# A change to a kernel

A Trainium2 kernel in raw Bass. Each change is traced through the code before it is run; then its result is given, and at the end why.

## The inputs

The reference program's inputs, by name, type and shape:

~~~text
L0_attn_x: float32 [2, 512, 256]
L0_attn_in_proj_w: float32 [10272, 256]
L0_attn_conv_w: float32 [6144, 1, 4]
L0_attn_conv_b: float32 [6144]
L0_attn_dt_bias: float32 [32]
L0_attn_A_log: float32 [32]
L0_attn_D: float32 [32]
L0_attn_norm_w: float32 [4096]
L0_attn_out_proj_w: float32 [256, 4096]
L0_ffn_expert_bias: float32 [8]
L0_ffn_gate_w: float32 [8, 256]
L0_ffn_w1: float32 [8, 128, 256]
L0_ffn_w2: float32 [8, 256, 128]
L0_ffn_w3: float32 [8, 128, 256]
L0_ffn_sw1: float32 [128, 256]
L0_ffn_sw2: float32 [256, 128]
L0_ffn_sw3: float32 [128, 256]
L0_c: float32 [2, 256]
L0_wmod: float32 [256, 1536]
L1_attn_Wq: float32 [128, 256]
L1_attn_Wk: float32 [128, 256]
L1_attn_Wv: float32 [256, 256]
L1_attn_Wo: float32 [256, 256]
L1_ffn_w_shared1: float32 [256, 176]
L1_ffn_w_shared2: float32 [176, 256]
L1_ffn_w1: float32 [8, 256, 176]
L1_ffn_w2: float32 [8, 176, 256]
L1_ffn_w_router: float32 [256, 8]
L1_c: float32 [2, 256]
L1_wmod: float32 [256, 1536]
~~~

## The kernel

This version passes the check below. Parts that the changes do not touch are left out, as marked.

~~~python
from contextlib import ExitStack
import concourse.bass as bass
from concourse import mybir
B, S, D = 2, 512, 256
T = B * S
P = 128
KT = D // P
NT = T // P
TB = S // P
H = 32
G = 8
NG = 8
HG = H // NG
LN_EPS = 1e-5
RMS_EPS = 1e-6
E = 8
E1 = E + 1
HID1 = 176
FT = (E1, -(-E1 * HID1 // P))
# ... lines 20 to 24 left out
N = B * H
FIRST = 4
ORDER = [HG * k + m for k in list(range(0, NG, 2)) + list(range(1, NG, 2)) for m in range(HG)]
NEG = -3.0e38
CST = 3 * P + H + E * E + QG + 2 * K
C_STACK = 3 * P
C_LOWER = C_STACK + H
C_BLOCK = C_LOWER + E * E
C_IOTA = C_BLOCK + QG
# ... lines 34 to 40 stand in the diff
    with ctx:
        def sb(name, shape, dt=fp32):
            return ctx.enter_context(nc.sbuf_tensor(name, shape, dt))
        def sem(name):
            return ctx.enter_context(nc.semaphore(name))
        bank = [ctx.enter_context(nc.psum_tensor(f"bank{n}", [P, 512], fp32)) for n in range(8)]
        x_sb = sb("x_sb", [P, NT, D])
        acc = sb("acc", [P, NT, D])
        xT = sb("xT", [P, 4, S])
        hT = xT[:, :, :].rearrange("p (k c) s -> p k (c s)", k=KT)
        hTs = sb("hTs", [P, 2, KT, T], bf16)
        cst = sb("cst", [P, CST])
        ident, tri, ones = cst[:, 0:P], cst[:, P:2 * P], cst[:, 2 * P:3 * P]
        identb = sb("identb", [P, P], bf16)
        cT = sb("cT", [P, 2 * KT * B])
        sc = sb("sc", [P, 2 * KT * B])
        mods = sb("mods", [P, 2, 4, KT, B])
        gm = sb("gm", [P, 2, 2, B, D])
        small = sb("small", [P, 2 * H + E])
# ... lines 60 to 65 left out
        router = sb("router", [P, 2, KT, E])
# ... lines 67 to 69 left out
        def sb(name, shape, dt=fp32):
            return scan.enter_context(nc.sbuf_tensor(name, shape, dt))
# ... lines 72 to 81 left out
        BT = sb("BT", [P, S])
        ug = sb("ug", [P, 2, S])
# ... lines 84 to 107 stand in the diff
        ysq = sb("ysq", [P, S])
        sqa = sb("sqa", [P, 2, S])
        ssv = sb("ssv", [P, TB])
        rg = sb("rg", [P, TB])
# ... lines 112 to 118 left out
        def sb(name, shape, dt=fp32):
            return later.enter_context(nc.sbuf_tensor(name, shape, dt))
        sel = sb("sel", [PIECES * E1, sum(FT) * P], bf16)
        F1 = max(FT)
        w13 = sb("w13", [P, F1, 512])
# ... lines 124 to 135 stand in the diff
        cbT = sb("cbT", [PIECES * E1, T], bf16)
        r1 = sb("r1", [P, NT])
# ... lines 138 to 140 left out
        fth = sb("fth", [P, 2, S])
        fg = sb("fg", [P, S])
# ... lines 143 to 150 stand in the diff
        wqk = sb("wqk", [P, 2, KT, P])
        wv = sb("wv", [P, KT, D])
        wo = sb("wo", [P, KT, D])
# ... lines 154 to 189 left out
        names = ("d_cst d_x d_c d_wm0 d_wm1 d_small d_wbc d_out "
                 "modp_done gmod_done sc_done mods_done gm_done thc_done scb_done "
                 "dve_seq pool_seq act_seq xh_done tr_done hT_done hts_done "
                 "dtp_done dtz_done dta_done dcs_done dex_done cs_done csT_p csr_done d_csd e_dt "
                 "bcp_done wbs_hi wbs_done idb_done "
                 "c_proj c_raw c_step c_th c_bc c_mm c_evac c_cbm d_chn "
# ... lines 196 to 203 stand in the diff
                 "a_code a_cT a_cTc a_oh a_gat a_vw a_iota a_vwt a_oc a_oT a_mask "
                 " a_Q a_tb a_arg a_E a_PV a_O5 a_qT a_qm a_att a_attT a_attc a_out a_x").split()
        q = {n: sem(n) for n in names}
        d_wA = [sem(f"d_wA{n}") for n in range(4)]
# ... lines 208 to 213 stand in the diff
        ROOT = 12
        def rsqrt_steps(dve, out, v, tmp, step, first):
            n = first
            nc.vector.tensor_scalar(tmp[0].bitcast(i32), v.bitcast(i32), 1, None,
                                    ALU.logical_shift_right).then_inc(step, 1)
            dve.wait_ge(step, n + 1)
# ... lines 220 to 242 left out
        def _(sp):
# ... lines 244 to 254 left out
            def load_slot(s):
# ... lines 256 to 263 left out
                if s % HG == HG - 1 and (h3 := head(s - 3)):
# ... lines 265 to 268 left out
                    sp.dma_start(wB[:, k % 2], io["wob"][hid:hid + HG].rearrange("h p d -> p h d")).then_inc(d_wB[k % 2], 16)
            sp.wait_ge(q["csr_done"], 1)
            for b in range(B):
                sp.dma_start(csd[b].rearrange("h (t n) -> (h t) n", n=P), csr[:, b * P:(b + 1) * P]).then_inc(q["d_csd"], 16)
            sp.wait_ge(q["d_csd"], 16 * B)
            for s in range(N + 3):
                load_slot(s)
# ... lines 276 to 294 stand in the diff
                return store()
            sp.dma_start(wqk[:], io["wqk"]).then_inc(q["d_attn"], 16)
            sp.dma_start(wv[:], io["wv"]).then_inc(q["d_attn"], 16)
            sp.dma_start(wo[:], io["wo"]).then_inc(q["d_attn"], 16)
            for pc, ready in enumerate(("a_q0", "a_q2", "a_qp")):
                sp.wait_ge(q[ready], 1)
# ... lines 301 to 310 left out
        def _(pe):
# ... lines 312 to 323 left out
            def gates():
                for L in range(2):
                    w = (wm, wm1)[L]
                    for n, m in enumerate((2, 5)):
                        for b in range(B):
                            o = (L * 2 + n) * B + b
                            for kt in range(KT):
                                last = nc.tensor.matmul(
                                    bank[o // 2][:, (o % 2) * D:(o % 2 + 1) * D],
                                    scb[:, (L * KT + kt) * B + b, :], w[:, kt, m * D:(m + 1) * D],
                                    start=kt == 0, stop=kt == KT - 1)
# ... lines 335 to 349 stand in the diff
            pe.wait_ge(q["d_small"], 64)
            for t in range(NT):
                for kt in range(KT):
# ... lines 353 to 401 left out
            def group_slot(s):
# ... lines 403 to 416 left out
                    turn_keys(bank[7])
                if r == 3:
# ... lines 419 to 424 stand in the diff
                    n, b, hid = h0
                    w = (wAh[:, n % 4, :], wAl[:, n % 2, :])
# ... lines 427 to 429 left out
                    else:
                        pe.wait_ge(q["cv_step"], 3 * n)
                    split_product(bank[0][:, :], lambda a, kt: w[a][:, kt * P:(kt + 1) * P],
                                  lambda a, kt: hTs[:, a, kt, b * S:(b + 1) * S]).then_inc(q["px"], 1)
                if e and e[0] == 0:
                    k = e[1]
# ... lines 436 to 445 stand in the diff
                    if n:
                        pe.wait_ge(q["xdt_done"], n)
# ... lines 448 to 453 left out
                if h2:
# ... lines 455 to 461 left out
                    last.then_inc(q["py"], 1)
                if e:
                    t, k = e
                    if t == 0:
                        pe.wait_ge(q["wo_done"], HG * (k + 1))
# ... lines 467 to 476 stand in the diff
                    pe.wait_ge(q["M_done"], n + 1)
                    if n:
                        pe.wait_ge(q["yc_done"], n)
# ... lines 480 to 495 left out
                if h0:
# ... lines 497 to 499 left out
                    split_product(bank[1][:, :], lambda a, kt: w[a][:, (KT + kt) * P:(KT + kt + 1) * P],
                                  lambda a, kt: hTs[:, a, kt, b * S:(b + 1) * S]).then_inc(q["pg"], 1)
            pe.wait_ge(q["wbs_done"], 1)
            pe.wait_ge(q["hts_done"], 4)
            pe.wait_ge(q["gm_done"], 4)
            first_rows(0)
            first_rows(1)
            for gq in range(FIRST):
# ... lines 508 to 528 stand in the diff
                    f, b, par = m % nf, m // nf, m % 2
                    n = number(f, b)
                    if n > 1:
                        pe.wait_ge(q["fa_done"], n - 1)
                    pe.wait_ge(q["fw_done"], (FT[0] if L else 0) + f + 1)
# ... lines 534 to 542 left out
                def rows_out(m):
                    f, b = m % nf, m // nf
                    pe.wait_ge(q["w2_done"], (FT[0] if L else 0) + f + 1)
                    pe.wait_ge(q["fhs_done"], number(f, b) + 1)
                    for t in range(TB):
                        for a, c in ((0, 0), (0, 1), (1, 0)):
                            last = nc.tensor.matmul(bank[6 + t // 2][:, (t % 2) * D:(t % 2 + 1) * D],
# ... lines 550 to 573 stand in the diff
                        for o in (6, 7):
# ... lines 575 to 581 stand in the diff
            def heads():
                transposed_rows(2)
                pe.wait_ge(q["d_attn"], 48)
                for b in range(B):
                    pe.wait_ge(q["hT_done"], 8 + KT * (b + 1))
# ... lines 587 to 594 left out
                def tokens_first(b):
# ... lines 596 to 610 left out
                    cT_ = bank[2][:, :].bitcast(bf16)
# ... lines 612 to 700 left out
            pe.wait_ge(q["a_x"], B)
            experts(1)
        @block.scalar
# ... lines 704 to 717 stand in the diff
            act.wait_ge(q["dtz_done"], 2)
            nc.scalar.activation(dtmp[:, 1], dtmp[:, 1], ACT.Exp).then_inc(q["act_seq"], 1)
            act.wait_ge(q["act_seq"], 1)
            nc.scalar.activation(dtmp[:, 1], dtmp[:, 1], ACT.Ln, bias=1.0).then_inc(q["act_seq"], 1)
            nc.scalar.activation(small[:, H:2 * H], small[:, H:2 * H], ACT.Exp).then_inc(q["act_seq"], 1)
# ... lines 723 to 725 left out
            def group_taps(gq, m, pa):
                last = nc.scalar.activation(ub(gq, m), pa, ACT.Identity, scale=bcp[:, gq % G, m, 3:4],
                                            bias=bcp[:, gq % G, m, 4:5])
# ... lines 729 to 778 left out
            def scan_slot(s):
# ... lines 780 to 803 left out
                if h0:
# ... lines 805 to 809 left out
                    for t in range(TB):
                        last = nc.scalar.activation(rel[:, t * P:(t + 1) * P], csb[:, n % 2, t * P:(t + 1) * P], ACT.Relu,
                                                    scale=-1.0, bias=cs[:, b * TB + t, hid:hid + 1])
# ... lines 813 to 845 left out
                first_evac(gq - 1)
# ... lines 847 to 873 stand in the diff
                for f in range(nf):
                    nc.scalar.activation(w2s[:, 0, f, :], w2[:, f, :], ACT.Copy).then_inc(q["w2_hi"], 1)
                def hidden(m):
# ... lines 877 to 882 left out
                    if L == 0:
                        nc.scalar.activation(sS[:, par, :], bank[3 * par + 2][:, :], ACT.Copy).then_inc(q["fs_c"], 1)
# ... lines 885 to 887 left out
                    else:
                        nc.scalar.activation(fth[:, par, :], bank[3 * par][:, :], ACT.Tanh, scale=0.5)\
# ... lines 890 to 895 stand in the diff
            def heads():
                modulate(2, 1)
# ... lines 898 to 904 left out
                def pieces(b, between):
                    for side in range(2):
# ... lines 907 to 909 left out
                        nc.scalar.activation(kd[:, side, :], ks[:, b, :], ACT.Identity,
                                             bias=ext[:, b, side:side + 1]).then_inc(q["a_kd"], 1)
# ... lines 912 to 939 left out
                def turned(b):
# ... lines 941 to 945 left out
                for b in range(B):
                    def part(i, n):
# ... lines 948 to 993 left out
        def _(dve):
            count = [0]
            def link(ins):
                count[0] += 1
                ins.then_inc(q["dve_seq"], 1)
                dve.wait_ge(q["dve_seq"], count[0])
# ... lines 1000 to 1006 left out
            def row_stats(b0, b1):
                for t in range(b0 * TB, b1 * TB):
                    last = nc.vector.bn_stats(stats[:, t, :], x_sb[:, t, :])
                link(last)
                for t in range(b0 * TB, b1 * TB):
                    last = nc.vector.bn_aggr(mv[:, t, :], stats[:, t, :])
                link(last)
                part = slice(b0 * TB, b1 * TB)
                link(nc.vector.tensor_scalar(nwt[:, 2, part], mv[:, part, 1], LN_EPS, None, ALU.add))
            def row_roots(b0, b1):
                part = slice(b0 * TB, b1 * TB)
                rsqrt_steps(dve, rstd[:, part], nwt[:, 2, part], (nwt[:, 0, part], nwt[:, 1, part]), q["dve_seq"],
                            count[0])
                count[0] += NWT
            def normal_rows(b0, b1):
                for b in range(b0, b1):
                    for t in range(b * TB, (b + 1) * TB):
                        last = nc.vector.tensor_scalar(acc[:, t, :], x_sb[:, t, :], mv[:, t, 0:1], rstd[:, t:t + 1],
                                                       ALU.subtract, ALU.mult)
                    last.then_inc(q["xh_done"], 1)
            def normalise(b0, b1):
# ... lines 1028 to 1041 stand in the diff
                for m in (1, 3):
                    last = nc.vector.tensor_scalar(mods[:, L, m], mods[:, L, m], 1.0, None, ALU.add)
# ... lines 1044 to 1114 left out
            def group_slot(s):
# ... lines 1116 to 1123 left out
                dve.wait_ge(q["c_raw"], 2 * gq + r + 1)
                for d in (1, 2, 3):
# ... lines 1126 to 1131 stand in the diff
                    if n > 0:
                        dve.wait_ge(q[name], n)
# ... lines 1134 to 1165 left out
                            nc.vector.tensor_copy(s_of(0), bank[4][:, 0:P]).then_inc(q["rc_step"], 1)
# ... lines 1167 to 1193 left out
                if h0:
# ... lines 1195 to 1198 left out
                    nc.vector.scalar_tensor_tensor(out=xT[:, n % 4, :], in0=bank[2][:, :], scalar=1.0, in1=u[:, n % 2, :],
                                                   op0=ALU.add, op1=ALU.mult).then_inc(q["xT_done"], 1)
                root(9, 10, 11)
                if e:
                    t, k = e
                    if t == 0:
                        dve.wait_ge(q["rg_step"], ROOT * (k + 1))
# ... lines 1206 to 1215 stand in the diff
                    dve.wait_ge(step, base + k)
                t0, t1 = nwt[:, 0, 0:TB], nwt[:, 1, 0:TB]
                if k == 0:
                    dve.wait_ge(q["ssq_done"], ng + 1)
                    ins = nc.vector.tensor_scalar(ssv[:], bank[4][:, S - P:S - P + TB], 1.0 / (HG * P), 16 * RMS_EPS,
                                                  ALU.mult, ALU.add)
                elif k == 1:
                    ins = nc.vector.tensor_scalar(t0.bitcast(i32), ssv[:].bitcast(i32), 1, None,
                                                  ALU.logical_shift_right)
                elif k == 2:
                    if ng:
                        dve.wait_ge(q["oa_done"], TB * ng)
                    ins = nc.vector.tensor_scalar(rg[:].bitcast(i32), t0.bitcast(i32), -1.0, float(0x5f3759df),
                                                  ALU.mult, ALU.add)
                elif k % 3 == 0:
                    ins = nc.vector.tensor_tensor(t0, rg[:], rg[:], ALU.mult)
                elif k % 3 == 1:
                    ins = nc.vector.scalar_tensor_tensor(out=t1, in0=t0, scalar=-0.5, in1=ssv[:], op0=ALU.mult,
                                                         op1=ALU.mult)
                else:
                    ins = nc.vector.scalar_tensor_tensor(out=rg[:], in0=t1, scalar=1.5, in1=rg[:], op0=ALU.add,
                                                         op1=ALU.mult)
                ins.then_inc(step, 1)
            dve.wait_ge(q["e_dt"], 2)
            dve.wait_ge(q["bcp_done"], 1)
# ... lines 1241 to 1305 stand in the diff
                    def since(name, m):
                        if type(m) is not int or m > 0:
                            dve.wait_ge(q[name], m)
                    if L == 0:
                        dve.wait_ge(q["fs_c"], n + 1)
# ... lines 1311 to 1335 left out
                def add_experts(b):
# ... lines 1337 to 1341 left out
                    link(last)
                    part = slice(b * TB, (b + 1) * TB)
                    nc.vector.tensor_tensor(x_sb[:, part, :], x_sb[:, part, :], xo[:], ALU.add).then_inc(q["xf_done"], 1)
# ... lines 1345 to 1350 stand in the diff
            experts(0)
            if stop == 1:
                return
            def heads():
# ... lines 1355 to 1393 left out
                def choice_ends(b, part):
                    done = TK * b + 1 + 2 * (K // 8)
                    for side in range(2):
# ... lines 1397 to 1402 left out
                        else:
                            ins = nc.vector.scalar_tensor_tensor(out=code[:, side, :], in0=rk[:, side, :],
# ... lines 1405 to 1422 left out
                    nc.vector.tensor_tensor(x_sb[:, part, :], x_sb[:, part, :], xo1, ALU.add).then_inc(q["a_x"], 1)
# ... lines 1424 to 1541 left out
        def _(pool):
            count = [0]
            def link(ins):
                count[0] += 1
                ins.then_inc(q["pool_seq"], 1)
                pool.wait_ge(q["pool_seq"], count[0])
# ... lines 1548 to 1628 left out
            def heads():
# ... lines 1630 to 1633 left out
                for b in range(B):
                    def piece(m, done, out, n, qq):
                        pool.wait_ge(q[done], 4 * b + n + 1)
                        view = pvr[:, qq, :].rearrange("p (t h) -> p t h", t=TB)
                        return nc.gpsimd.tensor_tensor(view if out is None else out, view, PV[:, :, m, :, qq], ALU.subtract)
                    for n, qq in enumerate((2, 3, 0, 1)):
# ... lines 1640 to 1647 stand in the diff
            heads()
# ... lines 1649 to 1651 left out
def kernel(**inputs):
# ... lines 1653 to 1658 left out
    I, GN = H * P, G * P
    rows = a("L0_attn_in_proj_w")
# ... lines 1661 to 1663 left out
    gate = km(rows[0:I].reshape(H, P, D))
# ... lines 1665 to 1673 left out
    chn = np.concatenate([
# ... lines 1675 to 1682 left out
    lower = np.tril(np.ones((E, E), f32), -1).reshape(1, E * E)
# ... lines 1684 to 1689 left out
    sel = np.concatenate([(e[None] == np.arange(E1)[:, None]).astype(f32) for e in expert], axis=1)
    w13_0 = np.stack([km(np.concatenate([a("L0_ffn_w1"), a("L0_ffn_sw1")[None]])),
                      km(np.concatenate([a("L0_ffn_w3"), a("L0_ffn_sw3")[None]]))], axis=2).reshape(P, E1, 512)
    w2_0 = np.concatenate([a("L0_ffn_w2"), a("L0_ffn_sw2")[None]]).transpose(2, 0, 1)
# ... lines 1694 to 1696 left out
    w13_1 = in1.reshape(KT, P, FT[1], P).transpose(1, 2, 0, 3).reshape(P, FT[1], 256)
    out1 = np.concatenate([a("L1_ffn_w2"), a("L1_ffn_w_shared2")[None]]).reshape(E1 * HID1, D)
    w2_1 = np.concatenate([out1, np.zeros((pad, D), f32)]).reshape(FT[1], P, D).transpose(1, 0, 2)
    router = np.stack([a("L0_ffn_gate_w").T, a("L1_ffn_w_router")]).reshape(2, KT, P, E).transpose(2, 0, 1, 3)
    wqk = np.stack([a("L1_attn_Wq").T, a("L1_attn_Wk").T]).reshape(2, KT, P, P).transpose(2, 0, 1, 3)
# ... lines 1702 to 1708 stand in the diff
        "cT": np.stack([a("L0_c"), a("L1_c")]).reshape(2, B, KT, P).transpose(3, 0, 2, 1).reshape(P, 2 * KT * B),
        "wmod": np.stack([a("L0_wmod"), a("L1_wmod")]).reshape(2, KT, P, 6 * D).transpose(0, 2, 1, 3),
        "small": np.concatenate([a("L0_attn_dt_bias"), a("L0_attn_A_log"), a("L0_ffn_expert_bias")]),
# ... lines 1712 to 1715 left out
    io = {n: nc.dram_tensor(f"in_{n}", v.shape, mybir.dt.from_np(v.dtype), kind="ExternalInput").ap()
          for n, v in feeds.items()}
    io["out"] = nc.dram_tensor("out", (T, D), mybir.dt.float32, kind="ExternalOutput").ap()
# ... lines 1719 to 1721 left out
~~~

## The check

Each version is built for the chip and then run in the instruction-level simulator with its race detector on. The run must end, and the outputs must be finite and agree with the reference within bounds. A version can fail by a data race, a semaphore race, a deadlock, NaN or inf, wrong values, a read of memory that it has not written, or a refusal by the build. The simulator fills memory that was never written with NaN and refuses most reads of bytes that still belong to an earlier tile. The race detector takes semaphore waits and drains, with what follows from them, as order. Queue order serves between TensorE's matmuls and transposes, except in the row-tile case below; on another engine it does not order a compute instruction's write after an earlier compute instruction's read, whatever the distance. It also counts as data races, when nothing orders them, two engines on one PSUM bank and 32-partition quadrant, reads included; two matmuls from different row tiles of one tiling mode into one bank and quadrant; and two Pool instructions in which different Q7 cores both read or both write the same 16 partitions, the cores being counted from each operand's start partition. A wait on an engine's compute instruction covers its earlier compute instructions. Most reads of SBUF or PSUM bytes last written under another tensor's name are refused, padding included.

## Change 1, to the kernel above

~~~diff
--- before.py
+++ after.py
@@ -34,7 +34,7 @@
 CH = 8
 PIECES = 3
 def build_block(nc, io, stop=None):
-    fp32, bf16, i32 = mybir.dt.float32, mybir.dt.bfloat16, mybir.dt.int32
+    fp32, bf16, i32, u16 = mybir.dt.float32, mybir.dt.bfloat16, mybir.dt.int32, mybir.dt.uint16
     ALU = mybir.AluOpType
     ACT = mybir.ActivationFunctionType
     ctx = ExitStack()
@@ -84,24 +84,24 @@
         wA = sb("wA", [P, 4, 512])
         wAh = wA[:, :, :].bitcast(bf16).rearrange("p a (n c) -> p a n c", c=2)[:, :, :, 1]
         wAl = sb("wAl", [P, 2, 512], bf16)
-        wB = sb("wB", [P, 2, HG, D])
-        chn = sb("chn", [P, H, CH])
         u = sb("u", [P, 2, S])
         thx = sb("thx", [P, 2, S])
         thg = sb("thg", [P, S])
-        gs = sb("gs", [P, 4, S])
         rel = sb("rel", [P, S])
-        scb = gs[:, 0:2, :].rearrange("p a (b n) -> p (a b) n", n=P)
         Em = sb("Em", [P, 2, S - P])
         Mm = sb("Mm", [P, 2, S])
+        xbuf = sb("xbuf", [P, 2 * S + 6 * (S - P)])
+        gs = sb("gs", [P, 4, S])
+        yv = sb("yv", [P, 2, S])
+        chn = sb("chn", [P, H, CH])
+        wB = sb("wB", [P, 2, HG, D])
+        scb = gs[:, 0:2, :].rearrange("p a (b n) -> p (a b) n", n=P)
         dtmp = Mm[:, :, :].rearrange("p a (b t h) -> p (a b) t h", t=NT, h=H)
         csq = dtmp[:, 0].rearrange("p t h -> p (t h)")
         csr = dtmp[:, 1].rearrange("p t h -> p (t h)")
-        xbuf = sb("xbuf", [P, 2 * S + 6 * (S - P)])
         Xdt = xbuf[:, 0:2 * S].rearrange("p (a n) -> p a n", a=2)
         Xw, CE, St = (xbuf[:, 2 * S + 2 * m * (S - P):2 * S + 2 * (m + 1) * (S - P)].rearrange("p (a n) -> p a n", a=2)
                       for m in range(3))
-        yv = sb("yv", [P, 2, S])
         def ub(gq, m):
             return (yv if gq < FIRST and gq % 2 else ug)[:, m, :]
         yb = sb("yb", [P, 8, S])
@@ -124,12 +124,10 @@
         w13s = sb("w13s", [P, 2, F1, 512], bf16)
         w2 = sb("w2", [P, F1, D])
         w2s = sb("w2s", [P, 2, F1, D], bf16)
-        selw = w2[0:PIECES * E1, :, :].rearrange("p f d -> p (f d)")[:, 0:sum(FT) * P]
         pr = sb("pr", [P, NT, E])
         prb = sb("prb", [P, NT, E])
-        rank = sb("rank", [P, NT, E])
-        cmpa = sb("cmpa", [P, NT, E, E])
-        cmpb = sb("cmpb", [P, NT, E, E])
+        best = sb("best", [P, NT, 8])
+        rest = sb("rest", [P, NT, E])
         comb = sb("comb", [P, NT, E1])
         cpt = sb("cpt", [P, NT, E1])
         cpb = sb("cpb", [P, NT, PIECES, E1], bf16)
@@ -143,8 +141,8 @@
         hf = sb("hf", [P, 3, S])
         hfh = hf[:, :, :].bitcast(bf16).rearrange("p f (n c) -> p f n c", c=2)[:, :, :, 1]
         hfl = sb("hfl", [P, 3, S], bf16)
+        zerob = sb("zerob", [P, P + S], bf16)
         xo = sb("xo", [P, TB, D])
-        zerob = sb("zerob", [P, P + S], bf16)
         later.close()
         def sb(name, shape, dt=fp32):
             return ctx.enter_context(nc.sbuf_tensor(name, shape, dt))
@@ -196,8 +194,8 @@
                  "wsplit wo_done px raw_done tr_x xdt_done pg thg_done gs_done e_done rel_done L_done "
                  "M_done c0_done cv_step thx_done xT_done xw_done ce_done ps rc_step py yc_done "
                  "yb_done ysq_done sq_add ssq_done out_done rg_step oa_done "
-                 "x1_done "
-                 "d_sel d_w13 d_w2 d_attn sel_done zb_done "
+                 ""
+                 "d_sel d_w13 d_w2 d_attn zb_done "
                  "rt_p rt_act rt_dve cp_done cpT_p cbT_done fw_hi fw_done "
                  "fu fs_c fa_done fth_done fh_done fhs_done w2_hi w2_done fout fg_done xf_done "
                  "a_qk a_v a_qkc a_q0 a_q1 a_q2 a_qp d_qst a_sel tk0 tk1 a_e8 a_ext a_kd a_kT a_pvs a_p0 a_p1 a_p2 a_pv "
@@ -208,6 +206,7 @@
         d_wB = [sem(f"d_wB{n}") for n in range(2)]
         d_cb = [sem(f"d_cb{n}") for n in range(2)]
         QB, VB = (0, 1, 3, 4), (2, 5)
+        DRAIN = (6, 7, 5, 2)
         GB = (0, 4)
         block = ctx.enter_context(nc.Block())
         NWT = 11
@@ -276,19 +275,20 @@
             def experts_load(L):
                 n = FT[L]
                 if L == 0:
-                    sp.wait_ge(q["x1_done"], 1)
+                    sp.wait_ge(q["py"], N)
+                    sp.wait_ge(q["rc_step"], 3 * N)
+                    sp.wait_ge(q["yc_done"], N)
                 else:
                     sp.wait_ge(q["a_x"], B)
-                sp.dma_start(selw, io["sel"]).then_inc(q["d_sel"], 16)
-                sp.dma_start(w13[:, 0:n, 0:io[f"w13_{L}"].shape[2]], io[f"w13_{L}"]).then_inc(q["d_w13"], 16)
-                sp.wait_ge(q["sel_done"], L + 1)
+                early = 3
+                w = io[f"w13_{L}"]
+                sp.dma_start(w13[:, 0:early, 0:w.shape[2]], w[:, 0:early]).then_inc(d_wA[L], 16)
+                sp.dma_start(sel[:].bitcast(u16), io["sel"]).then_inc(q["d_sel"], 16)
+                sp.dma_start(w13[:, early:n, 0:w.shape[2]], w[:, early:n]).then_inc(q["d_w13"], 16)
                 sp.dma_start(w2[:, 0:n, :], io[f"w2_{L}"]).then_inc(q["d_w2"], 16)
             def store():
                 sp.dma_start(io["out"].rearrange("(t p) d -> p t d", p=P), x_sb[:]).then_inc(q["d_out"], 16)
                 sp.wait_ge(q["d_out"], 16)
-            if stop == 0:
-                sp.wait_ge(q["x1_done"], 1)
-                return store()
             experts_load(0)
             sp.wait_ge(q["xf_done"], B)
             if stop == 1:
@@ -335,15 +335,30 @@
                 last.then_inc(q["gmod_done"], 1)
             pe.wait_ge(q["sc_done"], 1)
             modulation(0)
+            def turned_rows(n, b, ft, out):
+                pe.wait_ge(q["xh_done"], n * B + b + 1)
+                for t in range(TB):
+                    last = nc.tensor.transpose(out[:, t * P:(t + 1) * P],
+                                               acc[:, b * TB + t, ft * P:(ft + 1) * P], ident)
+                last.then_inc(q["tr_done"], 1)
             def transposed_rows(n):
                 for b in range(B):
-                    pe.wait_ge(q["xh_done"], n * B + b + 1)
                     for ft in range(KT):
-                        for t in range(TB):
-                            last = nc.tensor.transpose(
-                                bank[b * KT + ft][:, t * P:(t + 1) * P],
-                                acc[:, b * TB + t, ft * P:(ft + 1) * P], ident)
-                        last.then_inc(q["tr_done"], 1)
+                        turned_rows(n, b, ft, bank[b * KT + ft])
+            def routes(L, b, out):
+                pe.wait_ge(q["hT_done"], 4 * (2 * L + 1) + KT * (b + 1))
+                for t in range(TB):
+                    for kt in range(KT):
+                        last = nc.tensor.matmul(out[:, t * E:(t + 1) * E], hT[:, kt, (b * TB + t) * P:(b * TB + t + 1) * P],
+                                                router[:, L, kt, :], start=kt == 0, stop=kt == KT - 1)
+                last.then_inc(q["rt_p"], 1)
+            def turned_weights(L, b, out):
+                pe.wait_ge(q["cp_done"], B * L + b + 1)
+                cT_ = out.bitcast(bf16)
+                for t in range(TB):
+                    last = nc.tensor.transpose(cT_[0:PIECES * E1, t * P:(t + 1) * P],
+                                               cpb[:, b * TB + t, :, :].rearrange("p a e -> p (a e)"), identb[:])
+                last.then_inc(q["cpT_p"], 1)
             pe.wait_ge(q["d_cst"], 16)
             transposed_rows(0)
             pe.wait_ge(q["hT_done"], 4)
@@ -419,6 +434,16 @@
                     pe.wait_ge(q["c_evac"], 2 * gq + 1)
                     pe.wait_ge(q["c_bc"], 2 * gq + 2)
                     meet(gq, bank[7])
+            def out_product(t, k, out):
+                for m in range(HG):
+                    last = nc.tensor.matmul(out[:, 0:D], yb[:, HG * (k % 2) + m, t * P:(t + 1) * P],
+                                            wB[:, k % 2, m, :], start=m == 0, stop=m == HG - 1)
+                last.then_inc(q["out_done"], 1)
+            def square_sums(k):
+                for t in range(TB):
+                    last = nc.tensor.matmul(bank[4][:, S - P + t:S - P + t + 1], sqa[:, k % 2, t * P:(t + 1) * P],
+                                            ones[:, 0:1], start=True, stop=True)
+                last.then_inc(q["ssq_done"], 1)
             def scan_slot(s):
                 h0, h1, h2, e = head(s), head(s - 1), head(s - 2), out_tile(s)
                 if h0:
@@ -436,10 +461,7 @@
                     if s - 1 < N:
                         pe.wait_ge(q["rc_step"], 3 * (s - 1))
                     pe.wait_ge(q["sq_add"], 3 * (k + 1))
-                    for t in range(TB):
-                        last = nc.tensor.matmul(bank[4][:, S - P + t:S - P + t + 1], sqa[:, k % 2, t * P:(t + 1) * P],
-                                                ones[:, 0:1], start=True, stop=True)
-                    last.then_inc(q["ssq_done"], 1)
+                    square_sums(k)
                 if h1:
                     n = h1[0]
                     pe.wait_ge(q["xT_done"], n + 1)
@@ -467,10 +489,7 @@
                         pe.wait_ge(q["yb_done"], HG * (k + 1))
                     if TB * k + t:
                         pe.wait_ge(q["oa_done"], TB * k + t)
-                    for m in range(HG):
-                        last = nc.tensor.matmul(bank[6][:, 0:D], yb[:, HG * (k % 2) + m, t * P:(t + 1) * P],
-                                                wB[:, k % 2, m, :], start=m == 0, stop=m == HG - 1)
-                    last.then_inc(q["out_done"], 1)
+                    out_product(t, k, bank[6])
                 if h1:
                     n = h1[0]
                     pe.wait_ge(q["xdt_done"], n + 1)
@@ -508,21 +527,37 @@
                 if gq + 2 < FIRST:
                     first_rows(gq + 2)
                 first_products(gq)
-            for s in range(N + 6):
+            for s in range(N + 2):
+                if s == N + 1:
+                    pe.wait_ge(q["cv_step"], 3 * N)
+                    pe.wait_ge(q["gs_done"], N)
+                    for ft in range(KT):
+                        turned_rows(1, 0, ft, bank[ft])
                 scan_slot(s)
-            if stop == 0:
-                return
+            def drain():
+                k = N // HG - 1
+                pe.wait_ge(q["wo_done"], N)
+                pe.wait_ge(q["yb_done"], N)
+                pe.wait_ge(q["oa_done"], TB * k)
+                out_product(0, k, bank[DRAIN[0]])
+                pe.wait_ge(q["rc_step"], 3 * N)
+                pe.wait_ge(q["sq_add"], 3 * (k + 1))
+                square_sums(k)
+                out_product(1, k, bank[DRAIN[1]])
+                routes(0, 0, bank[3])
+                pe.wait_ge(q["yc_done"], N)
+                out_product(2, k, bank[DRAIN[2]])
+                pe.wait_ge(q["xT_done"], N)
+                pe.wait_ge(q["xdt_done"], N)
+                out_product(3, k, bank[DRAIN[3]])
+            drain()
             def experts(L):
                 n0, nf = 2 * L + 1, FT[L]
                 w13n = 2 if L == 0 else 1
-                transposed_rows(n0)
-                for t in range(NT):
-                    if t % TB == 0:
-                        pe.wait_ge(q["hT_done"], 4 * n0 + KT * (t // TB + 1))
-                    for kt in range(KT):
-                        last = nc.tensor.matmul(bank[6][:, t * E:(t + 1) * E], hT[:, kt, t * P:(t + 1) * P],
-                                                router[:, L, kt, :], start=kt == 0, stop=kt == KT - 1)
-                last.then_inc(q["rt_p"], 1)
+                if L:
+                    transposed_rows(n0)
+                    for b in range(B):
+                        routes(L, b, bank[6][:, b * TB * E:(b + 1) * TB * E])
                 def number(f, b):
                     return (FT[0] * B if L else 0) + nf * b + f
                 def products(m):
@@ -550,24 +585,44 @@
                                                     (hfh, hfl)[a][:, m % 3, t * P:(t + 1) * P], w2s[:, c, f, :],
                                                     start=False, stop=False, skip_group_check=True)
                     last.then_inc(q["fout"], 1)
-                pe.wait_ge(q["hts_done"], 4 * (L + 2))
+                def second_batch(m):
+                    free = bank[3 * ((m + 1) % 2) + 2]
+                    if m in (2, 3, 4, 6):
+                        pe.wait_ge(q["fs_c"], m + 2)
+                    if m in (2, 3):
+                        turned_rows(1, 1, m - 2, free)
+                    if m == 4:
+                        routes(0, 1, free)
+                    if m == 6:
+                        turned_weights(0, 1, free)
+                pe.wait_ge(q["hts_done"], 6 if L == 0 else 12)
                 products(0)
+                if L == 0:
+                    pe.wait_ge(q["rt_act"], 1)
+                    pe.wait_ge(q["rg_step"], ROOT * (N // HG - 1) + 1)
                 products(1)
-                pe.wait_ge(q["cp_done"], L + 1)
-                cT_ = bank[7][:, :].bitcast(bf16)
-                for t in range(NT):
-                    last = nc.tensor.transpose(cT_[0:PIECES * E1, t * P:(t + 1) * P],
-                                               cpb[:, t, :, :].rearrange("p a e -> p (a e)"), identb[:])
-                last.then_inc(q["cpT_p"], 1)
-                pe.wait_ge(q["cbT_done"], L + 1)
+                pe.wait_ge(q["d_sel"], 16 * (L + 1))
+                if L == 0:
+                    pe.wait_ge(q["oa_done"], N)
+                for b in range(1 if L == 0 else B):
+                    turned_weights(L, b, bank[7][:, b * S // 2:(b + 1) * S // 2])
+                pe.wait_ge(q["cbT_done"], B * L + (1 if L == 0 else B))
                 pe.wait_ge(q["zb_done"], L + 1)
-                pe.wait_ge(q["sel_done"], L + 1)
                 select(0)
                 select(1)
                 for m in range(B * nf):
                     if m + 2 < B * nf:
+                        if L == 0 and m + 2 == nf:
+                            pe.wait_ge(q["hts_done"], 8)
+                            pe.wait_ge(q["cbT_done"], B)
+                        if L == 0 and m in (3, 4):
+                            pe.wait_ge(q["hT_done"], 4 + KT + m - 2)
+                        if L == 0 and m == 5:
+                            pe.wait_ge(q["rt_act"], 2)
                         products(m + 2)
                         select(m + 2)
+                    if L == 0:
+                        second_batch(m)
                     if m % nf == 0:
                         if m:
                             pe.wait_ge(q["xf_done"], L * B + m // nf)
@@ -575,7 +630,6 @@
                             nc.tensor.matmul(bank[o][:, :], zerob[:, 0:P], zerob[:, P:], start=True, stop=False,
                                              skip_group_check=True)
                     rows_out(m)
-            pe.wait_ge(q["x1_done"], 1)
             experts(0)
             if stop == 1:
                 return
@@ -704,14 +758,16 @@
         def _(act):
             act.wait_ge(q["d_c"], 16)
             nc.scalar.activation(sc[:], cT[:], ACT.Tanh, scale=0.5).then_inc(q["thc_done"], 1)
+            def modulated(n, L, b, ft, rows):
+                act.wait_ge(q["tr_done"], 4 * n + b * KT + ft + 1)
+                nc.scalar.activation(hT[:, ft, b * S:(b + 1) * S], rows[:, :], ACT.Identity,
+                                     bias=mods[:, L, 2 * (n % 2), ft, b:b + 1],
+                                     scale=mods[:, L, 2 * (n % 2) + 1, ft, b:b + 1]).then_inc(q["hT_done"], 1)
             def modulate(n, L):
                 act.wait_ge(q["mods_done"], L + 1)
                 for b in range(B):
                     for ft in range(KT):
-                        act.wait_ge(q["tr_done"], 4 * n + b * KT + ft + 1)
-                        nc.scalar.activation(hT[:, ft, b * S:(b + 1) * S], bank[b * KT + ft][:, :], ACT.Identity,
-                                             bias=mods[:, L, 2 * (n % 2), ft, b:b + 1],
-                                             scale=mods[:, L, 2 * (n % 2) + 1, ft, b:b + 1]).then_inc(q["hT_done"], 1)
+                        modulated(n, L, b, ft, bank[b * KT + ft])
             modulate(0, 0)
             act.wait_ge(q["d_wbc"], 16)
             nc.scalar.activation(wbs[:, 0], wbf, ACT.Copy).then_inc(q["wbs_hi"], 1)
@@ -847,27 +903,31 @@
             first_evac(FIRST - 1)
             for s in range(N + 2):
                 scan_slot(s)
-            if stop == 0:
-                return
             def experts(L):
                 n0, nf = 2 * L + 1, FT[L]
                 w = 512 if L == 0 else 256
                 base = FT[0] * B if L else 0
-                modulate(n0, L)
-                act.wait_ge(q["d_w13"], 16 * (L + 1))
-                if L:
-                    act.wait_ge(q["a_x"], B)
+                def gate(b, logits):
+                    act.wait_ge(q["rt_p"], b + 1)
+                    nc.scalar.activation(pr[:, b * TB:(b + 1) * TB, :].rearrange("p t e -> p (t e)"), logits, ACT.Tanh,
+                                         scale=0.5).then_inc(q["rt_act"], 1)
                 def high_half(f):
                     nc.scalar.activation(w13s[:, 0, f, 0:w], w13[:, f, 0:w], ACT.Copy).then_inc(q["fw_hi"], 1)
-                for f in range(2 if L == 0 else nf):
+                if L == 0:
+                    act.wait_ge(q["yc_done"], N)
+                    for ft in range(KT):
+                        modulated(1, 0, 0, ft, bank[ft])
+                    gate(0, bank[3][:, 0:TB * E])
+                else:
+                    modulate(n0, L)
+                    act.wait_ge(q["a_x"], B)
+                act.wait_ge(d_wA[L], 16 * (N // 4 + 1 if L == 0 else N // 4 + 1))
+                for f in range(3):
                     high_half(f)
-                if L == 0:
-                    act.wait_ge(q["rt_p"], 1)
-                    nc.scalar.activation(pr[:].rearrange("p t e -> p (t e)"), bank[6][:, 0:NT * E], ACT.Tanh,
-                                         scale=0.5).then_inc(q["rt_act"], 1)
-                    for f in range(2, nf):
-                        high_half(f)
-                else:
+                act.wait_ge(q["d_w13"], 16 * (L + 1))
+                for f in range(3, nf):
+                    high_half(f)
+                if L:
                     act.wait_ge(q["rt_dve"], 1)
                     nc.scalar.activation(pr[:], pr[:], ACT.Exp).then_inc(q["rt_act"], 1)
                 act.wait_ge(q["d_w2"], 16 * (L + 1))
@@ -890,6 +950,10 @@
                             .then_inc(q["fth_done"], 1)
                 for m in range(B * nf):
                     hidden(m)
+                    if L == 0 and m in (3, 4):
+                        modulated(1, 0, 1, m - 3, bank[3 * (m % 2) + 2])
+                    if L == 0 and m == 5:
+                        gate(1, bank[5][:, 0:TB * E])
             experts(0)
             if stop == 1:
                 return
@@ -1028,14 +1092,16 @@
                 row_stats(b0, b1)
                 row_roots(b0, b1)
                 normal_rows(b0, b1)
+            def split_part(n, b, ft):
+                dve.wait_ge(q["hT_done"], 4 * n + b * KT + ft + 1)
+                part = slice(b * S, (b + 1) * S)
+                link(nc.vector.tensor_copy(hTs[:, 0, ft, part], hT[:, ft, part]))
+                nc.vector.tensor_tensor(hTs[:, 1, ft, part], hT[:, ft, part], hTs[:, 0, ft, part],
+                                        ALU.subtract).then_inc(q["hts_done"], 1)
             def split_rows(n):
                 for b in range(B):
                     for ft in range(KT):
-                        dve.wait_ge(q["hT_done"], 4 * n + b * KT + ft + 1)
-                        part = slice(b * S, (b + 1) * S)
-                        link(nc.vector.tensor_copy(hTs[:, 0, ft, part], hT[:, ft, part]))
-                        nc.vector.tensor_tensor(hTs[:, 1, ft, part], hT[:, ft, part], hTs[:, 0, ft, part],
-                                                ALU.subtract).then_inc(q["hts_done"], 1)
+                        split_part(n, b, ft)
             def take_modulation(L):
                 dve.wait_ge(q["modp_done"], L + 1)
                 link(nc.vector.tensor_copy(mods[:, L].rearrange("p b c d -> p (b c d)"), bank[4][:, 0:16]))
@@ -1126,6 +1192,16 @@
                     if d > 1:
                         dve.wait_ge(q["c_step"], 6 * gq + 3 * r + d - 1)
                     group_tap(gq, r, d, bank[7])
+            def out_added(t, k, out):
+                row = k // NG * TB + t
+                nc.vector.scalar_tensor_tensor(out=acc[:, row, :], in0=out[:, 0:D], scalar=rg[:, t:t + 1],
+                                               in1=acc[:, row, :], op0=ALU.mult, op1=ALU.add).then_inc(q["oa_done"], 1)
+            def gated_rows(b):
+                part = slice(b * TB, (b + 1) * TB)
+                dve.wait_ge(q["oa_done"], H * (b + 1))
+                link(nc.vector.tensor_tensor(acc[:, part, :], acc[:, part, :],
+                                             gm[:, 0, 0, b, :].unsqueeze(1).to_broadcast([P, TB, D]), ALU.mult))
+                link(nc.vector.tensor_tensor(x_sb[:, part, :], x_sb[:, part, :], acc[:, part, :], ALU.add))
             def scan_slot(s):
                 h0, h1, h2, e = head(s), head(s - 1), head(s - 2), out_tile(s)
                 def since(name, n):
@@ -1206,10 +1282,16 @@
                     if TB * k + t:
                         dve.wait_ge(q["oa_done"], TB * k + t)
                     dve.wait_ge(q["out_done"], TB * k + t + 1)
-                    row = k // NG * TB + t
-                    nc.vector.scalar_tensor_tensor(out=acc[:, row, :], in0=bank[6][:, 0:D], scalar=rg[:, t:t + 1],
-                                                   in1=acc[:, row, :], op0=ALU.mult, op1=ALU.add).then_inc(q["oa_done"], 1)
+                    out_added(t, k, bank[6])
                 group_slot(s)
+                if s == N - 14:
+                    gated_rows(0)
+                if s == N - 12:
+                    row_stats(0, 1)
+                if s == N - 10:
+                    row_roots(0, 1)
+                if s == N - 8:
+                    normal_rows(0, 1)
             def root_step(k, ng):
                 step, base = q["rg_step"], ROOT * ng
                 if ng or k:
@@ -1241,65 +1323,95 @@
             for gq in range(FIRST):
                 first_group(gq)
             clamp_gates(0)
-            for s in range(N + 6):
+            for s in range(N + 2):
                 scan_slot(s)
-            dve.wait_ge(q["oa_done"], TB * NG * B)
-            for b in range(B):
-                part = slice(b * TB, (b + 1) * TB)
-                link(nc.vector.tensor_tensor(acc[:, part, :], acc[:, part, :],
-                                             gm[:, 0, 0, b, :].unsqueeze(1).to_broadcast([P, TB, D]), ALU.mult))
-            nc.vector.tensor_tensor(x_sb[:], x_sb[:], acc[:], ALU.add).then_inc(q["x1_done"], 1)
-            dve.wait_ge(q["x1_done"], 1)
-            if stop == 0:
-                return
             def experts(L):
                 n0, nf = 2 * L + 1, FT[L]
                 base = FT[0] * B if L else 0
-                normalise(L, B)
-                dve.wait_ge(q["d_sel"], 16 * (L + 1))
-                nc.vector.tensor_copy(sel[:], selw).then_inc(q["sel_done"], 1)
-                nc.vector.memset(zerob[:], 0.0).then_inc(q["zb_done"], 1)
-                split_rows(n0)
+                def scores(b):
+                    part = slice(b * TB, (b + 1) * TB)
+                    dve.wait_ge(q["rt_act"], b + 1)
+                    link(nc.vector.tensor_scalar(pr[:, part], pr[:, part], 0.5, 0.5, ALU.mult, ALU.add))
+                    link(nc.vector.tensor_tensor(prb[:, part], pr[:, part],
+                                                 small[:, 2 * H:2 * H + E].unsqueeze(1).to_broadcast([P, TB, E]), ALU.add))
+                def two_best(crit, b0, b1):
+                    part = slice(b0 * TB, b1 * TB)
+                    for t in range(b0 * TB, b1 * TB):
+                        last = nc.vector.max(best[:, t, :], crit[:, t, :])
+                    link(last)
+                    link(nc.vector.memset(best[:, part, 2:8], -NEG))
+                    for t in range(b0 * TB, b1 * TB):
+                        last = nc.vector.match_replace(rest[:, t, :], best[:, t, :], crit[:, t, :], NEG)
+                    nc.vector.memset(comb[:, part, E:E1], 1.0)
+                    link(last)
+                    link(nc.vector.scalar_tensor_tensor(out=comb[:, part, 0:E], in0=rest[:, part], scalar=NEG,
+                                                        in1=pr[:, part], op0=ALU.is_equal, op1=ALU.mult))
+                def weight_pieces(b0, b1):
+                    part = slice(b0 * TB, b1 * TB)
+                    link(nc.vector.tensor_copy(cpb[:, part, 0, :], comb[:, part]))
+                    link(nc.vector.tensor_tensor(cpt[:, part], comb[:, part], cpb[:, part, 0, :], ALU.subtract))
+                    link(nc.vector.tensor_copy(cpb[:, part, 1, :], cpt[:, part]))
+                    nc.vector.tensor_tensor(cpb[:, part, 2, :], cpt[:, part], cpb[:, part, 1, :], ALU.subtract)\
+                        .then_inc(q["cp_done"], b1 - b0)
+                def keep_weights(b, turned):
+                    dve.wait_ge(q["cpT_p"], B * L + b + 1)
+                    nc.vector.tensor_copy(cbT[:, b * S:(b + 1) * S], turned.bitcast(bf16)[0:PIECES * E1, 0:S])\
+                        .then_inc(q["cbT_done"], 1)
                 if L == 0:
-                    dve.wait_ge(q["rt_act"], 1)
-                    link(nc.vector.tensor_scalar(pr[:], pr[:], 0.5, 0.5, ALU.mult, ALU.add))
-                    link(nc.vector.tensor_tensor(prb[:], pr[:],
-                                                 small[:, 2 * H:2 * H + E].unsqueeze(1).to_broadcast([P, NT, E]), ALU.add))
-                    crit = prb
+                    k = N // HG - 1
+                    for ft in range(KT):
+                        split_part(1, 0, ft)
+                    link(nc.vector.memset(zerob[:], 0.0))
+                    for step in range(ROOT):
+                        root_step(step, k)
+                    dve.wait_ge(q["rg_step"], ROOT * (k + 1))
+                    for t in range(2):
+                        dve.wait_ge(q["out_done"], TB * k + t + 1)
+                        out_added(t, k, bank[DRAIN[t]])
+                    scores(0)
+                    two_best(prb, 0, 1)
+                    for t in range(2, TB):
+                        dve.wait_ge(q["out_done"], TB * k + t + 1)
+                        out_added(t, k, bank[DRAIN[t]])
+                    weight_pieces(0, 1)
+                    dve.sem_inc(q["zb_done"], 1)
+                    gated_rows(1)
+                    keep_weights(0, bank[7][:, 0:S // 2])
+                    row_stats(1, B)
                 else:
-                    dve.wait_ge(q["rt_p"], 2)
+                    normalise(1, B)
+                    nc.vector.memset(zerob[:], 0.0).then_inc(q["zb_done"], 1)
+                    split_rows(n0)
+                    dve.wait_ge(q["rt_p"], 2 * B)
                     z = bank[6][:, 0:NT * E].rearrange("p (t e) -> p t e", t=NT)
                     link(nc.vector.tensor_reduce(r1[:], z, mybir.AxisListType.X, ALU.max))
                     nc.vector.tensor_tensor(pr[:], z, r1[:].unsqueeze(2).to_broadcast([P, NT, E]), ALU.subtract)\
                         .then_inc(q["rt_dve"], 1)
-                    dve.wait_ge(q["rt_act"], 2)
+                    dve.wait_ge(q["rt_act"], B + 1)
                     link(nc.vector.tensor_reduce(r1[:], pr[:], mybir.AxisListType.X, ALU.add))
                     link(nc.vector.reciprocal(r1[:], r1[:]))
                     link(nc.vector.tensor_tensor(pr[:], pr[:], r1[:].unsqueeze(2).to_broadcast([P, NT, E]), ALU.mult))
-                    crit = pr
-                theirs = crit[:].unsqueeze(2).to_broadcast([P, NT, E, E])
-                own = crit[:].unsqueeze(3).to_broadcast([P, NT, E, E])
-                lower = cst[:, C_LOWER:C_LOWER + E * E].rearrange("p (a c) -> p a c", a=E).unsqueeze(1)\
-                    .to_broadcast([P, NT, E, E])
-                nc.vector.tensor_tensor(cmpa[:], theirs, own, ALU.is_gt)
-                link(nc.vector.tensor_tensor(cmpb[:], theirs, own, ALU.is_equal))
-                link(nc.vector.tensor_tensor(cmpb[:], cmpb[:], lower, ALU.mult))
-                link(nc.vector.tensor_tensor(cmpa[:], cmpa[:], cmpb[:], ALU.add))
-                link(nc.vector.tensor_reduce(rank[:], cmpa[:], mybir.AxisListType.X, ALU.add))
-                nc.vector.memset(comb[:, :, E:E1], 1.0)
-                link(nc.vector.scalar_tensor_tensor(out=comb[:, :, 0:E], in0=rank[:], scalar=2.0, in1=pr[:],
-                                                    op0=ALU.is_lt, op1=ALU.mult))
-                if L:
+                    two_best(pr, 0, B)
                     link(nc.vector.tensor_reduce(r1[:], comb[:, :, 0:E], mybir.AxisListType.X, ALU.add))
                     link(nc.vector.reciprocal(r1[:], r1[:]))
                     link(nc.vector.tensor_tensor(comb[:, :, 0:E], comb[:, :, 0:E],
                                                  r1[:].unsqueeze(2).to_broadcast([P, NT, E]), ALU.mult))
-                link(nc.vector.tensor_copy(cpb[:, :, 0, :], comb[:]))
-                link(nc.vector.tensor_tensor(cpt[:], comb[:], cpb[:, :, 0, :], ALU.subtract))
-                link(nc.vector.tensor_copy(cpb[:, :, 1, :], cpt[:]))
-                nc.vector.tensor_tensor(cpb[:, :, 2, :], cpt[:], cpb[:, :, 1, :], ALU.subtract).then_inc(q["cp_done"], 1)
-                dve.wait_ge(q["cpT_p"], L + 1)
-                nc.vector.tensor_copy(cbT[:], bank[7][:, :].bitcast(bf16)[0:PIECES * E1, :]).then_inc(q["cbT_done"], 1)
+                    weight_pieces(0, B)
+                    for b in range(B):
+                        keep_weights(b, bank[7][:, b * S // 2:(b + 1) * S // 2])
+                def second_batch(m):
+                    if m == 0:
+                        row_roots(1, B)
+                        normal_rows(1, B)
+                    if m in (4, 5):
+                        split_part(1, 1, m - 4)
+                    if m == 5:
+                        scores(1)
+                        two_best(prb, 1, B)
+                    if m == 6:
+                        weight_pieces(1, B)
+                    if m == 7:
+                        keep_weights(1, bank[5][:, :])
                 def hidden(m):
                     n, par = base + m, m % 2
                     b0, b1, b2 = (bank[3 * par + m][:, :] for m in range(3))
@@ -1345,6 +1457,8 @@
                     dve.wait_ge(q["xf_done"], L * B + b + 1)
                 for m in range(B * nf):
                     hidden(m)
+                    if L == 0:
+                        second_batch(m)
                     if m > nf and m % nf == 1:
                         add_experts(m // nf - 1)
                 add_experts(B - 1)
@@ -1640,8 +1754,6 @@
                         piece(0, "a_p0", None, n, qq).then_inc(q["a_p1"], 1)
                     for n, qq in enumerate((2, 3, 0, 1)):
                         piece(1, "a_p2", PV[:, :, 2, :, qq], n, qq).then_inc(q["a_pv"], 1)
-            if stop == 0:
-                return
             low_halves(0)
             if stop == 1:
                 return
@@ -1702,7 +1814,7 @@
     wv = a("L1_attn_Wv").reshape(P, 2, D).transpose(2, 1, 0).reshape(KT, P, D).transpose(1, 0, 2)
     wo = a("L1_attn_Wo").T.reshape(KT, P, D).transpose(1, 0, 2)
     feeds = {
-        "sel": np.tile(sel, (PIECES, 1)), "w13_0": w13_0, "w2_0": w2_0, "w13_1": w13_1, "w2_1": w2_1,
+        "sel": (np.tile(sel, (PIECES, 1)) * 0x3F80).astype(np.uint16), "w13_0": w13_0, "w2_0": w2_0, "w13_1": w13_1, "w2_1": w2_1,
         "router": router, "wqk": wqk, "wv": wv, "wo": wo,
         "x": a("L0_attn_x").reshape(T, D),
         "cst": consts,
~~~

### Trace

1. Hunks in order.
- `u16` added.
- Scan-scope tiles reordered; `wB`, `chn`, `gs` move towards the end.
- `selw`, `rank`, `cmpa`, `cmpb` dropped; `best`, `rest` added; `zerob` placed before `xo`.
- Semaphores `x1_done`, `sel_done` removed; `DRAIN = (6, 7, 5, 2)`.
- SP `experts_load`: waits `py` N, `rc_step` 3N, `yc_done` N; early `w13` part on `d_wA[L]`; `sel` loaded as u16.
- PE helpers `turned_rows`, `routes`, `turned_weights`, `out_product`, `square_sums`; scan runs N+2 slots; `drain` uses banks 6, 4, 7, 3, 5, 2; `second_batch` uses banks 2 and 5.
- ACT: `modulated`, `gate`, split `high_half`.
- DVE: `split_part`, `out_added`, `gated_rows`, batch-0 norm inside the scan, `two_best`, `weight_pieces`, `keep_weights`, `second_batch`.
- Pool `stop == 0` return dropped; the host feeds `sel` as 0x3F80 words.

2. Numbers. N = 64, HG = 4, TB = 4, FT = (9, 13), since 9·176/128 = 12.4. The last group is k = 15. `oa_done` totals 64, which equals N and `H * (b + 1)` at b = 1. `sel` holds 0x3F80, bf16 1.0; source and destination are both u16, so the SP DMA does not cast.

3. `d_wA[L]`. With 64 heads over `wAh[:, n % 4]`, each semaphore ends the scan at 16·16 if each head adds one increment, and the load lines are left out. ACT waits for 16·17 on `d_wA[0]` for L = 0 and on `d_wA[1]` for L = 1, the count after the one new DMA. Is a scan load still in flight on it? SP first waits `py` 64, a PE product of the last head, after PE consumed those weights. The target is unambiguous.

4. Counters.
- `tr_done`: 4 after `transposed_rows(0)`, 5 and 6 at s = 65, 7 and 8 at m = 2, 3. ACT waits `4n + b·KT + ft + 1` = 5, 6, 7, 8.
- `hT_done`: `routes(0,0)` waits 6, `routes(0,1)` waits 8, L = 1 waits 14 and 16.
- `rt_p`: 1, 2, then 4 = `2 * B`. `rt_act`: 1, 2, then 3 = `B + 1`.
- `cp_done`: 1, 2, then one step of 2 to 4; PE waits 3 and 4, both met by that single increment.
- `cpT_p` and `cbT_done` run 1 to 4; waits 1, 2 and 4.
- `xh_done`: 3 at s = 56, 4 at DVE m = 0.
All of these agree.

5. Placement of `out_tile`. The old loop ran to s = 69 and the new one ends at 65, with four tiles moved to `drain`. That puts tile (t, k) at 4k + 6 + t; the definition is left out. Batch 0 then ends at k = 7, t = 3, s = 37. `gated_rows(0)` at s = 50 waits `oa_done` 32, long met. Rows 0–3 of `acc` are not touched by k ≥ 8 (`k // NG * TB`).

6. Is the drain a cycle? PE: `out_product(0)`, `square_sums`, `out_product(1)`, `routes` waiting `hT_done` 6. ACT supplies that after `yc_done` 64 and `tr_done` 6, both issued earlier. DVE `split_part` needs `hT_done` 5, 6, `root_step(0)` needs `ssq_done` 16, and `out_added` needs `out_done` 61–64. No PE wait there needs a later DVE step. Whether the DVE scan still emits root steps for group 15 before s = 66 is in left-out lines.

7. Banks in the drain.
- Banks 0, 1: PE writes after `cv_step` 3N and `gs_done` N.
- Bank 6: after `oa_done` 60.
- Bank 5: after `yc_done` 64. Bank 2: after `xT_done`, whose instruction reads `bank[2]`, and after `xdt_done`.
- `products(0)` waits `hts_done` 6, which follows ACT's reads of banks 0, 1.
- `products(1)` on banks 3, 4 waits `rt_act` 1 and `rg_step` 181, the read of `bank[4]` in root step 0.
- `turned_weights` into bank 7 and `select` into 2, 5 come after `oa_done` 64.
This relies on `products` using `3·par` and `3·par + 1` and `select` using `+ 2`, as the ACT lines suggest.

8. `second_batch` on PE. At m = 2, `free` is bank 5; `fs_c` 4 means ACT copied the select of n = 3 out of bank 5. ACT runs `hidden(3)`, then reads `bank[3·1 + 2]` = 5. At m = 3, PE waits `hT_done` 7 before `select(5)` overwrites bank 5, then uses bank 2 after `fs_c` 5. ACT reads bank 2 at m = 4, and PE waits `hT_done` 8 at m = 4. `routes` goes to bank 5 after `fs_c` 6; PE at m = 5 waits `rt_act` 2. At m = 6 bank 5 is taken after `fs_c` 8. DVE `keep_weights(1, bank[5])` runs after `hidden(7)`, and PE at m = 7 waits `cbT_done` 2 before `select(9)`. `hidden(7)` needs `products(7)` and `select(7)`, both issued at m = 5, and no later PE work. `weight_pieces` at DVE m = 6 precedes PE's `cp_done` wait without needing later PE work. The chain closes.

9. `zb_done` for L = 0 is a bare `dve.sem_inc`. The Trainium skill, "PSUM — Partial Sum Buffer", warns that a sequencer increment is no completion signal. Here the memset is wrapped in `link`, whose wait precedes the increment. The bank 6/7 zeroing follows `cbT_done` 1 and `oa_done` 64.

10. `two_best`. `max` fills 8 values, columns 2:8 become +3e38, and `match_replace` marks the two best with NEG. The comparison scalar NEG is the same fp32 value. The unlinked `comb` memset is issued after `last`, so `link(last)` does not cover it. The next link, on the `scalar_tensor_tensor`, covers it before `weight_pieces` reads column E. For the second call the earlier reads of `comb` were on other rows, or, at L = 1, covered by later links.

11. `hT` against scan buffers. `hT` views `xT`, whose slots `n % 4` the scan still uses. With k = 2, `hT[:, ft, 0:S]` is slot 2·ft, so batch 0 writes slots 0 and 2, those of heads 60 and 62. ACT first waits `yc_done` 64. Batch 0 of `hTs` is last read at head 31. Both hold.

12. Early loads over scan memory. `sel`, `w13` and `w2` reuse scan-scope bytes while the drain still reads `yb`, `sqa`, `ssv`, `rg`, `wB`. Per partition: `sel` 5632, `w13` 26624, `w13s` 26624, `w2` 13312, `w2s` 13312 bytes, so the DMA targets end at 72192. The printed scan tiles before `gs` sum to about 59 KiB, plus left-out lines 72–81; `gs`, `yv`, `chn` add 13312 before `wB`. `wB` therefore starts past 72192. `w2s` (to 85504) is written by ACT after `d_w2` only, and `zerob` is set before root step 0. Whether these overlap `wB`, `yb` or `sqa` depends on unprinted sizes. The reorder places drain-live tiles late, and the printed lines show no overlap. `w2` and `w13s` may land on `gs`, `u`, `Mm`; the waits `py`, `rc_step`, `yc_done` mark the last head's stages.

13. DVE `normal_rows(0,1)` at s = 56 writes `acc` rows read by linked instructions. `normal_rows(1)` at m = 0 follows the links of `gated_rows(1)`. `row_roots(0,1)` uses `nwt[:, 0, 0:4]` and `nwt[:, 1, 0:4]`, the same bytes as `t0`, `t1` of `root_step`. At s = 54 it sits at the slot end. Root steps of group k lie just before tile 4k + 6, and 54 = 4·12 + 6. Group 12 finishes in slot 54 before its tile (`rg_step` waited); whether group 13 has begun by then is in left-out lines. The printed `root(9, 10, 11)` precedes the t = 0 tile, and `square_sums` runs at `e[0] == 0`, which suggests a root spread over several slots, starting after that. A later `t0` write waits only on `rg_step`, but the links of `row_roots` and the scan waits precede it.

14. Weighing. Counters, banks and wait chains close on printed lines. The open risks are the overlap of early-written expert tiles with drain-live scan tiles and the shared `nwt` scratch. The riskiest new access is the early `w13`/`w2` load, closed by `sp.wait_ge(q["yc_done"], N)` and its two neighbours together with the reorder. A pass is forecast, with a data race as the likeliest alternative.

Verdict before the run: it passes the check (chance of passing: 50 in 100).

### Result

The version failed with a data race.

~~~text
PsumBankConflict: PSUM bank conflict (core 0): DVE READ(bank7) and the earlier PE WRITE(bank7) both use PSUM bank 7, partitions 0-31, and nothing orders them: the earlier instruction is PE instruction #3742 and engine DVE is only synchronized with PE instructions through #3738.
Prior Instruction I-5474 :  PE Matmult out=[dt.bfloat16@bank7_set+896:[[1024, 27], [1, 128]]] in=[dt.bfloat16@identb_set:[[128, 128], [1, 128]], dt.bfloat16@cpb_set+189:[[216, 128], [1, 27]]] start_tensor_calc=True stop_tensor_calc=True is_transpose=True tile_size=(128, 32) tile_position=(0, 0)  update:S[cpT_p]++1
Current Instruction I-13191 : DVE TensorCopy wait:S[cpT_p]>=3 out=[dt.bfloat16@cbT_set:[[1024, 27], [1, 512]]] in=[dt.bfloat16@bank7_set:[[1024, 27], [1, 512]]]  update:S[cbT_done]++1
~~~

## Trying a fix

The DVE copy waits `cpT_p` >= 3 and reads 512 bf16 columns of bank 7, so it is `keep_weights(0, ...)` at L = 1, where `B * L + b + 1` is 3. The PE write starts at column 896 = 512 + 3·128 and reads `cpb` at 189 = 7·27: batch 1, t = 3. It is #3742, four transposes past #3738, the last that DVE has waited for. The change split one copy per layer into two, each waiting for its own batch, while at L = 1 both `turned_weights` calls share bank 7 and nothing on PE separates them. Disjoint columns do not help, since the bank and quadrant are the unit. The repair tried here puts DVE's first read behind both increments, count 4. L = 0 needs nothing: bank 7 gets one batch, bank 5 the other. `routes` shares bank 6 at L = 1, but its reader already waits `2 * B`.

~~~diff
--- before.py
+++ after.py
@@ -1398,4 +1398,5 @@
                                                  r1[:].unsqueeze(2).to_broadcast([P, NT, E]), ALU.mult))
                     weight_pieces(0, B)
+                    dve.wait_ge(q["cpT_p"], B * (L + 1))
                     for b in range(B):
                         keep_weights(b, bank[7][:, b * S // 2:(b + 1) * S // 2])
~~~

With `cpT_p` at 4 both sets of transposes are complete before either copy reads bank 7, and PE's next write there follows `cbT_done` 4. No cycle arises: one `cp_done` increment of 2 releases both `turned_weights` calls, and PE waits for `cbT_done` only after them. The later wait for 3 is already met. The remaining risk is a fault further on in `experts(1)` that this stop hid; its printed counts agree, so a pass is likely. Chance of passing: 88 in 100.

The patched version passed the check.

The run confirms the cause and that nothing else failed in the simulator; the patched version was not run on a chip. The patch cures the fault. The first copy in `experts(1)` can no longer overlap batch 1's transposes, an overlap that one bank and quadrant does not allow anyway; the change's split is kept. The wait inside `keep_weights` remains and is already met at L = 1; a larger count there for L = 1 would mend it as well.

## Why change 1 failed

The rule is in the Trainium skill, "PSUM — Partial Sum Buffer": two engines may not use one bank and 32-partition quadrant at once, even at different addresses. The original kernel was safe because it raised `cpT_p` once, after all `NT` transposes. By that page a chip is harmed too where the accesses overlap in time: `PSUM_COLLISION`, status 1004, mostly wrong data read (not run).

The trace in hindsight. Step 4 says "`cpT_p` and `cbT_done` run 1 to 4; waits 1, 2 and 4". Those are the `cbT_done` waits. The `cpT_p` waits are 1, 2, 3 and 4, and 3 is the faulty one. The step checked that counts are reached, not what TensorE does after each increment. It even noted that one increment meets both `cp_done` waits. Steps 7 and 8 traced banks for L = 0 only, so step 14's "banks and wait chains close" was unearned. The two printed `bank[7][:, b * S // 2:(b + 1) * S // 2]` loops show the conflict.

Step 12's "about 59 KiB" is false: the printed tiles before `gs` sum to 49152 bytes. With 13312 added that is 62464, so "`wB` therefore starts past 72192" did not follow from printed lines. Step 14 called the early load "closed by" three waits together with the reorder; none of those waits covers the drain's reads of `wB`, so that too rested on left-out lines. Step 13's "a root spread over several slots" does not follow from the printed lines either: `square_sums(k)`, which root step 0 waits for, is issued at `e[0] == 0`, the same slot in which the t = 0 tile waits for `ROOT * (k + 1)`. The lines behind the open risks of steps 12 and 13 stand unchanged in the patched version, which passed the simulator.

To carry over. When one PSUM fill and its copy-out are split into parts that share a bank and quadrant, check for every value of the loop variables that the reader's wait covers all TensorE writes to that bank and quadrant that are not themselves held back until the read is done, not only those to its own columns.
